# A change to a kernel

A Trainium2 kernel in Tile for eight cores. Each change is traced through the code before it is run; then its result is given, and at the end why.

## The inputs

From the reference program:

~~~python
kernel_name = 'mk_seq_postln_d1_jaxref_r8_3449e5'
~~~

The reference program's inputs, by name, type and shape, before any split over the cores:

~~~text
L0_attn_x: bfloat16 [2, 1024, 256]
L0_attn_Wq: bfloat16 [256, 256]
L0_attn_Wk: bfloat16 [256, 64]
L0_attn_Wv: bfloat16 [256, 64]
L0_attn_Wo: bfloat16 [256, 256]
L0_ffn_router_w: bfloat16 [8, 256]
L0_ffn_gate_up_proj: bfloat16 [8, 256, 1024]
L0_ffn_down_proj: bfloat16 [8, 512, 256]
L0_ffn_shared_gate_w: bfloat16 [256, 512]
L0_ffn_shared_up_w: bfloat16 [256, 512]
L0_ffn_shared_down_w: bfloat16 [512, 256]
~~~

## The kernel

This version passes the check below.

~~~python
from contextlib import ExitStack
import ml_dtypes
import numpy as np
import concourse.bass as bass
import concourse.tile as tile
from concourse import mybir
from concourse.replica_groups import get_cc_xor_peer_info
BF = mybir.dt.bfloat16
F32 = mybir.dt.float32
U32 = mybir.dt.uint32
I32 = mybir.dt.int32
OP = mybir.AluOpType
AF = mybir.ActivationFunctionType
AX = mybir.AxisListType
ET = mybir.EngineType
SLOPES = [2.0 ** (-0.5 * (i + 1)) for i in range(4)]
PAIRS = [
    [(0, 0, 128), (1, 0, 128)],
    [(2, 0, 128), (3, 0, 128)],
    [(1, 1, 128), (0, 1, 96)],
    [(2, 1, 128), (3, 1, 128)],
    [(3, 2, 128), (2, 2, 64)],
]
CAP = 64
QK2 = 6300.0
def input_shard_spec():
    return {"L0_attn_x": ("core_a", None, None)}
def _bf(a):
    return a.astype(ml_dtypes.bfloat16).astype(np.float64)
def _consts():
    c = np.zeros((8, 128, 32), np.float32)
    p = np.arange(128, dtype=np.float64)
    c[:, :, 0] = (np.arange(8) % 4 != 0).astype(np.float32)[:, None]
    c[:, :, 1] = 256.0 * (np.arange(8) % 4)[:, None] + p
    c[:, :, 2] = 1e-5
    c[:, :, 5:7] = -0.5
    c[:, :, 8:16] = 8.0 - np.arange(8)
    for g in range(4):
        c[:, 32 * g + 16 : 32 * g + 18, 3:5] = 1.0
        c[:, 32 * g + 18, 4] = -512.0 * SLOPES[g]
        c[:, 32 * g : 32 * g + 16, 16 + g] = 1.0
    return c
def _ktab():
    k = np.zeros((128, 512), np.float64)
    col = np.arange(512, dtype=np.float64)
    for g in range(4):
        v = 4.0 * SLOPES[g] * (col - 320)
        k[32 * g + 16] = _bf(v)
        k[32 * g + 17] = v - _bf(v)
        k[32 * g + 18] = 1.0
    return k.astype(ml_dtypes.bfloat16)
class _Slots:
    def __init__(self, pool, places):
        self.pool, self.places, self.n = pool, places, 0
    def tile(self, shape, dtype, name, tag):
        at = self.places[self.n % len(self.places)]
        self.n += 1
        return self.pool.tile(shape, dtype, name=f"{name}{tag}{self.n}", offset=at)
def kernel(tc, ins, outs):
    nc = tc.nc
    x = ins["L0_attn_x"]
    out = outs[0]
    V, S, G, T = nc.vector, nc.scalar, nc.gpsimd, nc.tensor
    cdram = nc.inline_tensor(_consts(), name="kconst")
    kdram = nc.inline_tensor(_ktab(), name="kbias")
    with ExitStack() as stack:
        P = stack.enter_context(tc.sbuf_pool(name="sb", bufs=1))
        W = stack.enter_context(tc.sbuf_pool(name="wk", bufs=3))
        PP = stack.enter_context(tc.psum_pool(name="ps", bufs=1))
        PS, PO, PM = _Slots(PP, (0, 4096)), _Slots(PP, (8192, 10240)), _Slots(PP, (12288, 14336))
        stack.enter_context(tc.manual_schedule(engines={ET.PE, ET.Activation, ET.DVE, ET.Pool, ET.SP}))
        wq = P.tile([128, 2, 256], BF, name="wq")
        wk = P.tile([128, 2, 64], BF, name="wk")
        wv = P.tile([128, 2, 64], BF, name="wv")
        wo = P.tile([128, 2, 256], BF, name="wo")
        rw = P.tile([8, 256], BF, name="rw")
        sgw = P.tile([128, 2, 512], BF, name="sgw")
        suw = P.tile([128, 2, 512], BF, name="suw")
        sdw = P.tile([128, 4, 256], BF, name="sdw")
        gu = P.tile([128, 8, 2, 1024], BF, name="gu")
        dn = P.tile([128, 8, 4, 256], BF, name="dn")
        xo = P.tile([128, 2, 256], BF, name="xo")
        xh = P.tile([128, 2, 256], BF, name="xh")
        cst = P.tile([128, 32], F32, name="cst")
        ktab = P.tile([128, 512], BF, name="ktab")
        kn = lambda ap: ap.rearrange("(n p) d -> p n d", p=128)
        nc.scalar.dma_start(out=wk[:], in_=kn(ins["L0_attn_Wk"]))
        nc.scalar.dma_start(out=wq[:], in_=kn(ins["L0_attn_Wq"]))
        nc.scalar.dma_start(out=ktab[:], in_=kdram[:, :])
        S.preload_act_table_set("exp_and_others")
        pid_sp = nc.sync.partition_id()
        r_sp = nc.sync.snap(pid_sp % 4)
        nc.sync.dma_start(out=xo[:], in_=kn(x[0, bass.ds(r_sp * 256, 256), :]))
        nc.sync.dma_start(out=cst[:], in_=cdram[bass.ds(pid_sp, 1)].rearrange("o p f -> (o p) f"))
        nc.sync.dma_start(out=xh[:], in_=kn(x[0, bass.ds(((r_sp + 3) % 4) * 256, 256), :]))
        nc.sync.dma_start(out=wv[:], in_=kn(ins["L0_attn_Wv"]))
        nc.sync.dma_start(out=wo[:], in_=kn(ins["L0_attn_Wo"]))
        nc.sync.dma_start(out=rw[:], in_=ins["L0_ffn_router_w"][:, :])
        nc.sync.dma_start(out=sgw[:], in_=kn(ins["L0_ffn_shared_gate_w"]))
        nc.sync.dma_start(out=suw[:], in_=kn(ins["L0_ffn_shared_up_w"]))
        nc.sync.dma_start(out=sdw[:], in_=kn(ins["L0_ffn_shared_down_w"]))
        for e in range(8):
            nc.sync.dma_start(out=gu[:, e], in_=kn(ins["L0_ffn_gate_up_proj"][e]))
            nc.sync.dma_start(out=dn[:, e], in_=kn(ins["L0_ffn_down_proj"][e]))
        ident = P.tile([128, 128], BF, name="ident")
        tri = P.tile([128, 128], BF, name="tri")
        upx = P.tile([128, 128], BF, name="upx")
        onesb = P.tile([128, 128], BF, name="onesb")
        G.memset(onesb[:], 1.0)
        G.affine_select(out=ident[:], in_=onesb[:], pattern=[[-1, 128]], compare_op=OP.is_equal, fill=0.0, base=0, channel_multiplier=1)
        G.affine_select(out=upx[:], in_=onesb[:], pattern=[[1, 128]], compare_op=OP.is_gt, fill=0.0, base=0, channel_multiplier=-1)
        G.affine_select(out=tri[:], in_=onesb[:], pattern=[[1, 128]], compare_op=OP.is_ge, fill=0.0, base=0, channel_multiplier=-1)
        io512 = P.tile([128, 512], BF, name="io512")
        G.iota(io512[:], pattern=[[1, 512]], base=-256, channel_multiplier=0, allow_small_or_imprecise_dtypes=True)
        eoff = P.tile([128, 8], BF, name="eoff")
        G.iota(eoff[:], pattern=[[CAP, 8]], base=-256, channel_multiplier=0, allow_small_or_imprecise_dtypes=True)
        junk = P.tile([128, 512], BF, name="junk")
        wqp = P.tile([128, 2, 4, 4, 32], BF, name="wqp")
        wkp = P.tile([128, 2, 4, 32], BF, name="wkp")
        wva = P.tile([128, 2, 4, 17], BF, name="wva")
        xT = P.tile([128, 2, 512], BF, name="xT")
        V.memset(junk[:].bitcast(U32), 0)
        V.memset(wkp[:].rearrange("p k g d -> p (k g d)").bitcast(U32), 0)
        V.memset(wqp[:].rearrange("p k j g d -> p (k j g d)").bitcast(U32), 0)
        V.memset(wva[:], 0.0)
        def warm(n, w=512):
            jp = PM.tile([128, 512], F32, name="jp", tag="m")
            for _ in range(n):
                T.matmul(jp[:, 0:w], onesb[:], junk[:, 0:w], start=True, stop=True)
        warm(7)
        V.tensor_copy(wkp[:, :, :, 0:16], wk[:].rearrange("p k (g d) -> p k g d", g=4))
        for k in range(2):
            V.tensor_copy(wqp[:, k, :, :, 0:16], wq[:, k, :].rearrange("p (g j d) -> p j g d", g=4, j=4))
        tps = []
        for xx in (xo, xh):
            tp = PO.tile([128, 2, 256], BF, name="tp", tag="o")
            for h in range(2):
                for n in range(2):
                    T.transpose(tp[:, h, n * 128 : n * 128 + 128], xx[:, n, h * 128 : h * 128 + 128], ident[:])
            tps.append(tp)
        V.tensor_copy(xT[:, :, 256:512], tps[0][:])
        S.copy(xT[:, :, 0:256], tps[1][:])
        kO = P.tile([128, 256], BF, name="kO")
        kH = P.tile([128, 256], BF, name="kH")
        qT = [P.tile([128, 4, 128], BF, name=f"qT{t}") for t in range(2)]
        def k_proj(pool, tag, lo):
            kps = pool.tile([128, 256], F32, name="kps", tag=tag)
            for k in range(2):
                T.matmul(kps[:], wkp[:, k].rearrange("p g d -> p (g d)"), xT[:, k, lo : lo + 256], start=k == 0, stop=k == 1)
            return kps
        def q_proj(pool, tag, t):
            qps = pool.tile([128, 4, 128], F32, name="qps", tag=tag)
            for j in range(4):
                for k in range(2):
                    T.matmul(qps[:, j, :], wqp[:, k, j].rearrange("p g d -> p (g d)"), xT[:, k, 256 + 128 * t : 384 + 128 * t], start=k == 0, stop=k == 1)
            return qps
        kps = k_proj(PM, "m", 256)
        V.tensor_tensor(kO[:], kps[:], ktab[:, 256:512], OP.add)
        qps = q_proj(PM, "m", 0)
        S.activation(qT[0][:], qps[:], AF.Identity, bias=cst[:, 3:4])
        rwT = P.tile([128, 2, 8], BF, name="rwT")
        rwc = P.tile([128, 2, 8], F32, name="rwc")
        rwp = P.tile([128, 2, 2, 8], BF, name="rwp")
        woT = P.tile([128, 2, 256], BF, name="woT")
        wrp = P.tile([128, 2, 2, 8], BF, name="wrp")
        def router_weights():
            rtp = PM.tile([128, 2, 8], BF, name="rtp", tag="m")
            for k in range(2):
                T.transpose(rtp[:, k, :], rw[:, k * 128 : k * 128 + 128], ident[0:8, 0:8])
            V.tensor_copy(rwT[:], rtp[:])
            wtp = PM.tile([128, 2, 256], BF, name="wtp", tag="m")
            for h in range(2):
                for n in range(2):
                    T.transpose(wtp[:, h, n * 128 : n * 128 + 128], wo[:, n, h * 128 : h * 128 + 128], ident[:])
            V.tensor_copy(woT[:], wtp[:])
            yield
            swp = PM.tile([128, 8], F32, name="swp", tag="m")
            for k in range(2):
                T.matmul(swp[:], onesb[:], rwT[:, k, :], start=k == 0, stop=k == 1)
            for k in range(2):
                V.scalar_tensor_tensor(rwc[:, k, :], swp[:], -1.0 / 256.0, rwT[:, k, :], OP.mult, OP.add)
            V.tensor_copy(rwp[:, 0], rwc[:])
            V.tensor_tensor(rwp[:, 1], rwc[:], rwp[:, 0], OP.subtract)
            yield
            wrs = PM.tile([128, 2, 8], F32, name="wrs", tag="m")
            for n in range(2):
                for h in range(2):
                    for w in range(2):
                        T.matmul(wrs[:, n, :], woT[:, h, n * 128 : n * 128 + 128], rwp[:, w, h, :], start=h + w == 0, stop=h + w == 2)
            V.tensor_copy(wrp[:, 0], wrs[:])
            V.tensor_tensor(wrp[:, 1], wrs[:], wrp[:, 0], OP.subtract)
            yield
        rwg = router_weights()
        kps = k_proj(PO, "o", 0)
        V.tensor_tensor(kH[:], kps[:], ktab[:, 0:256], OP.add)
        pts = {}
        first = [True, True]
        o = []
        o_bank = []
        vaH = P.tile([128, 2, 4, 17], BF, name="vaH")
        vaO = P.tile([128, 2, 4, 17], BF, name="vaO")
        G.memset(vaO[:], 1.0)
        G.tensor_copy(vaH[:], cst[:, 0:1, None, None].to_broadcast([128, 2, 4, 17]))
        def s_step(u):
            t, pr = divmod(u, 5)
            s = PS.tile([128, 1024], F32, name="s", tag="s")
            w = 0
            for g, d, nq in PAIRS[pr]:
                kb = 2 + t - d
                kk = (kH, kO)[kb // 2][32 * g : 32 * g + 32, (kb % 2) * 128 : (kb % 2) * 128 + 128]
                T.matmul(s[:, w : w + 4 * nq], kk, qT[t][32 * g : 32 * g + 32, :, 0:nq], start=True, stop=True)
                w += 4 * nq
            pt = W.tile([128, 1024], BF, name="pt", bufs=5)
            S.activation(pt[:, 0:w], s[:, 0:w], AF.Exp, scale=0.25)
            pts[u] = pt
        def mask(u):
            pv = pts[u][:].rearrange("p (n q) -> p n q", n=8)
            V.tensor_tensor(pv, pv, tri[:, None, :].to_broadcast([128, 8, 128]), OP.mult)
        def av_step(u):
            t, pr = divmod(u, 5)
            w = 0
            for g, d, nq in PAIRS[pr]:
                for j in range(4):
                    T.matmul(o[t][0:nq, 4 * g + j, :], pts[u][:, w : w + nq], (vaH, vaO)[(2 + t - d) // 2][:, (t - d) % 2, g, :], start=first[t], stop=pr == 4, skip_group_check=True)
                    first[t] = False
                    w += nq
        s_step(0)
        s_step(1)
        V.tensor_copy(wva[:, :, :, 0:16], wv[:].rearrange("p k (g d) -> p k g d", g=4))
        next(rwg)
        vps = PM.tile([128, 4, 4, 17], F32, name="vps", tag="m")
        for b in (2, 3, 0, 1):
            for k in range(2):
                T.matmul(vps[:, b].rearrange("p g d -> p (g d)"), xT[:, k, 128 * b : 128 * b + 128], wva[:, k].rearrange("p g d -> p (g d)"), start=k == 0, stop=k == 1)
        V.tensor_copy(vaO[:, :, :, 0:16], vps[:, 2:4, :, 0:16])
        s_step(2)
        qps = q_proj(PO, "o", 1)
        o_bank.append(PO.tile([128, 512], F32, name="o0", tag="o"))
        o.append(o_bank[0][:, 0:272].rearrange("p (h d) -> p h d", h=16))
        mask(0)
        V.tensor_scalar(qT[1][:], qps[:], cst[:, 4:5], None, OP.add)
        mask(1)
        V.tensor_scalar(vaH[:, :, :, 0:16], vps[:, 0:2, :, 0:16], cst[:, 0:1], None, OP.mult)
        o_bank.append(PO.tile([128, 512], F32, name="o1", tag="o"))
        o.append(o_bank[1][:, 0:272].rearrange("p (h d) -> p h d", h=16))
        strips = P.tile([128, 4], BF, name="strips")
        sqq = P.tile([128, 2, 512], BF, name="sqq")
        sqk = P.tile([128, 256], BF, name="sqk")
        G.tensor_copy(strips[:], cst[:, 16:20])
        G.tensor_tensor(sqk[:], kO[:], kO[:], OP.mult)
        for t in range(2):
            qf = qT[t][:].rearrange("p j q -> p (j q)")
            G.tensor_tensor(sqq[:, t, :], qf, qf, OP.mult)
        ev = [P.tile([128, 8, 256], BF, name=f"ev{t}") for t in range(2)]
        kall = P.tile([1, 8, 1], F32, name="kall")
        cc = stack.enter_context(
            tc.collective(replica_groups=[list(range(8))], shared_outs=[ev[0][:], ev[1][:], kall[:]], sems=7)
        )
        def logits_x(lg, t):
            for w in range(2):
                for k in range(2):
                    T.matmul(lg, xT[:, k, 256 + 128 * t : 384 + 128 * t], rwp[:, w, k, :], start=w + k == 0, stop=False)
        def logits_o(lg, oT):
            for w in range(2):
                for k in range(2):
                    T.matmul(lg, oT[:, k, :], wrp[:, w, k, :], start=False, stop=w + k == 2)
        st = P.tile([128, 2, V.BN_STATS_DIM], F32, name="st")
        mv = P.tile([128, 2, V.BN_AGGR_DIM], F32, name="mv")
        rs = [P.tile([128, 1], F32, name=f"rs{t}") for t in range(2)]
        nb = P.tile([128, 1], F32, name="nb")
        mx = [P.tile([128, 1], F32, name=f"mx{t}") for t in range(2)]
        mlg = [P.tile([128, 1], F32, name=f"mlg{t}") for t in range(2)]
        sc = [P.tile([128, 1], F32, name=f"sc{t}") for t in range(2)]
        oh = [P.tile([128, 8], BF, name=f"oh{t}") for t in range(2)]
        pos = [P.tile([128, 1], F32, name=f"pos{t}") for t in range(2)]
        pj = [P.tile([128, 8], F32, name=f"pj{t}") for t in range(2)]
        pm = [P.tile([128, 512], BF, name=f"pm{t}") for t in range(2)]
        x1b = [P.tile([128, 256], BF, name=f"x1b{t}") for t in range(2)]
        x1s = [P.tile([128, 256], BF, name=f"x1s{t}") for t in range(2)]
        x1T = [P.tile([128, 2, 128], BF, name=f"x1T{t}") for t in range(2)]
        rec = [P.tile([128, 16], F32, name=f"rec{t}") for t in range(2)]
        on = [P.tile([128, 16, 16], BF, name=f"on{t}") for t in range(2)]
        oT = [P.tile([128, 2, 128], BF, name=f"oT{t}") for t in range(2)]
        lgs, yps = {}, {}
        def rstd(dst, var):
            V.tensor_scalar(var, var, 1e-5, None, OP.add)
            G.tensor_tensor(dst, var, cst[:, 5:6], OP.pow)
        def c_norm(t):
            V.reciprocal(rec[t][:], o[t][:, :, 16])
            V.tensor_tensor(on[t][:], o[t][:, :, 0:16], rec[t][:, :, None].to_broadcast([128, 16, 16]), OP.mult)
        def c_lgx(t):
            lgs[t] = PM.tile([128, 8], F32, name="lg", tag="m")
            logits_x(lgs[t][:], t)
        def c_res(t):
            yps[t] = PO.tile([128, 256], F32, name=f"yps{t}", tag="o")
            T.matmul(yps[t][:], ident[:], xo[:, t, :], start=True, stop=False)
        def c_T(t):
            otp = PM.tile([128, 2, 128], BF, name="otp", tag="m")
            onf = on[t][:].rearrange("p h d -> p (h d)")
            for k in range(2):
                T.transpose(otp[:, k, :], onf[:, k * 128 : k * 128 + 128], ident[:])
            V.tensor_copy(oT[t][:], otp[:])
        def c_mm(t):
            logits_o(lgs[t][:], oT[t])
            for k in range(2):
                T.matmul(yps[t][:], oT[t][:, k, :], wo[:, k, :], start=False, stop=k == 1)
            V.tensor_reduce(mx[t][:], lgs[t][:], AX.X, OP.max)
            V.tensor_tensor(oh[t][:], lgs[t][:], mx[t][:].to_broadcast([128, 8]), OP.is_ge)
            V.bn_stats(st[:, t, :], yps[t][:])
            V.tensor_scalar(mlg[t][:], mx[t][:], 0.5, None, OP.mult)
            V.bn_aggr(mv[:, t, :], st[:, t, :])
            rstd(rs[t][:], mv[:, t, 1:2])
        pres = {}
        def c_pre(t):
            pres[t] = PM.tile([128, 8], F32, name="pre", tag="m")
            T.matmul(pres[t][:], onesb[0:1, :], eoff[0:1, :], start=True, stop=False)
            if t:
                T.matmul(pres[t][:], onesb[:], oh[0][:], start=False, stop=False)
            T.matmul(pres[t][:], upx[:], oh[t][:], start=False, stop=True)
        def c_pj(t):
            V.scalar_tensor_tensor(pj[t][:], pres[t][:], 1.0, oh[t][:], OP.mult, OP.mult, accum_out=pos[t][:])
        def c_pm(t):
            V.tensor_scalar(pm[t][:], io512[:], pos[t][:], None, OP.is_equal)
        def c_x1b(t):
            if t:
                V.tensor_scalar(x1b[t][:], yps[t][:], mv[:, t, 0:1], rs[t][:], OP.subtract, OP.mult)
            else:
                V.scalar_tensor_tensor(nb[:], mv[:, t, 0:1], -1.0, rs[t][:], OP.mult, OP.mult)
                S.activation(x1b[t][:], yps[t][:], AF.Identity, bias=nb[:], scale=rs[t][:])
        def c_x1s(t):
            V.tensor_scalar(sc[t][:], sc[t][:], 0.5, 0.5, OP.mult, OP.add)
            V.tensor_scalar(x1s[t][:], x1b[t][:], sc[t][:], None, OP.mult)
        def c_tanh(t):
            S.activation(sc[t][:], mlg[t][:], AF.Tanh, scale=rs[t][:])
        def c_x1T(t):
            xtp = PM.tile([128, 2, 128], BF, name="xtp", tag="m") if t else xtp0
            for k in range(2):
                T.transpose(xtp[:, k, :], x1b[t][:, k * 128 : k * 128 + 128], ident[:])
            S.copy(x1T[t][:], xtp[:])
        BANK = (0, 2048, 4096, 6144)
        shg, shu, sg, sa = {}, {}, {}, {}
        def sh_mm(t, name, w, bank, fs=range(4), into=None):
            ps = into or PP.tile([128, 4, 128], F32, name=f"{name}{t}", offset=BANK[bank])
            for f in fs:
                for k in range(2):
                    T.matmul(ps[:, f, :], w[:, k, f * 128 : f * 128 + 128], x1T[t][:, k, :], start=k == 0, stop=k == 1)
            return ps
        def sh_silu(t):
            sg[t] = W.tile([128, 4, 128], BF, name="sg")
            sa[t] = W.tile([128, 4, 128], BF, name="sa")
            S.activation(sg[t][:], shg[t][:], AF.Silu)
        def sh_mul(t):
            V.tensor_tensor(sa[t][:], shu[t][:], sg[t][:], OP.mult)
        ops = {}
        def sh_down(t):
            ops[t] = PO.tile([128, 256], F32, name=f"ops{t}", tag="o")
            T.matmul(ops[t][:], ident[:], x1b[t][:], start=True, stop=False, skip_group_check=True)
            for f in range(4):
                T.matmul(ops[t][:], sa[t][:, f, :], sdw[:, f, :], start=False, stop=False, skip_group_check=True)
        pmT = [P.tile([128, 4, 128], BF, name=f"pmT{t}") for t in range(2)]
        def pm_T(t, eng):
            ptp = PM.tile([128, 4, 128], BF, name="ptp", tag="m")
            for c in range(4):
                T.transpose(ptp[:, c, :], pm[t][:, c * 128 : c * 128 + 128], ident[:])
            eng(pmT[t][:], ptp[:])
        ys = [P.tile([128, 256], BF, name=f"ys{c}") for c in range(4)]
        eas = {}
        xsA = P.tile([128, 2, 128], BF, name="xsA")
        xsB = P.tile([128, 2, 384], BF, name="xsB")
        def gu_step(e, bank):
            gp = PM.tile([128, 2, 4, CAP], F32, name=f"gp{e}", tag="m") if bank is None else PP.tile([128, 2, 4, CAP], F32, name=f"gp{e}", offset=BANK[bank])
            for c in range(8):
                for k in range(2):
                    xk = xsA[:, k, e * CAP : e * CAP + CAP] if e < 2 else xsB[:, k, e * CAP - 128 : e * CAP - 64]
                    T.matmul(gp[:, c // 4, c % 4, :], gu[:, e, k, c * 128 : c * 128 + 128], xk, start=k == 0, stop=k == 1)
            eg = W.tile([128, 4, CAP], BF, name="eg")
            eas[e] = W.tile([128, 4, CAP], BF, name="ea", bufs=8)
            S.activation(eg[:], gp[:, 0], AF.Silu)
            V.tensor_tensor(eas[e][:], gp[:, 1], eg[:], OP.mult)
        def dn_step(pr, copy=S.copy):
            yp = PM.tile([128, 256], F32, name="yp", tag="m")
            for f in range(4):
                for el in range(2):
                    T.matmul(yp[el * 64 : el * 64 + 64, :], eas[2 * pr + el][:, f, :], dn[:, 2 * pr + el, f, :], start=f == 0, stop=f == 3, skip_group_check=True)
            copy(ys[pr][:], yp[:])
        def comb(c, t):
            T.matmul(ops[t][:], pmT[t][:, c, :], ys[c][:], start=False, stop=c == 3, skip_group_check=True)
        def fill_o(n, t=1):
            for _ in range(n):
                T.matmul(o_bank[t][:, 272:512], onesb[:], junk[:, 0:240], start=first[t], stop=False, skip_group_check=True)
        s_step(3)
        av_step(0)
        fill_o(3, 0)
        next(rwg)
        s_step(4)
        fill_o(1, 0)
        av_step(1)
        s_step(5)
        av_step(2)
        s_step(6)
        fill_o(2, 0)
        av_step(3)
        next(rwg)
        av_step(4)
        c_norm(0)
        mask(5)
        s_step(7)
        fill_o(2)
        c_lgx(0)
        s_step(8)
        c_T(0)
        c_res(0)
        mask(6)
        fill_o(2)
        c_mm(0)
        s_step(9)
        fill_o(1)
        av_step(5)
        fill_o(2)
        av_step(6)
        av_step(7)
        c_pre(0)
        c_x1b(0)
        c_tanh(0)
        c_pj(0)
        av_step(8)
        fill_o(1)
        av_step(9)
        xtp0 = PP.tile([128, 2, 128], BF, name="xtp0", offset=BANK[0])
        xps = PP.tile([128, 2, 512], F32, name="xps", offset=BANK[2])
        def fill(n):
            for _ in range(n):
                T.matmul(xps[:, 0, :], onesb[:], junk[:], start=True, stop=True)
        c_norm(1)
        fill(1)
        c_x1T(0)
        S.preload_act_table_set("silu_and_others")
        c_pm(0)
        c_lgx(1)
        fill(1)
        c_T(1)
        c_res(1)
        c_x1s(0)
        shg[0] = sh_mm(0, "shg", sgw, 1, (0, 1))
        c_mm(1)
        sh_mm(0, "shg", sgw, 1, (2, 3), shg[0])
        sh_silu(0)
        c_pre(1)
        c_pj(1)
        shu[0] = sh_mm(0, "shu", suw, 0)
        c_pm(1)
        sh_mul(0)
        for k in range(2):
            T.matmul(xps[:, k, :], x1s[0][:, k * 128 : k * 128 + 128], pm[0][:], start=True, stop=False)
        c_tanh(1)
        pm_T(0, S.copy)
        c_x1b(1)
        c_x1s(1)
        sh_down(0)
        c_x1T(1)
        pm_T(1, S.copy)
        for k in range(2):
            T.matmul(xps[:, k, :], x1s[1][:, k * 128 : k * 128 + 128], pm[1][:], start=False, stop=True)
        V.tensor_copy(xsA[:], xps[:, :, 0:128])
        S.copy(xsB[:], xps[:, :, 128:512])
        shg[1] = sh_mm(1, "shg", sgw, 1)
        gu_step(0, 0)
        sh_silu(1)
        gu_step(1, None)
        nps = PM.tile([128, 10, 4], F32, name="nps", tag="m")
        for t in range(2):
            for j in range(4):
                T.matmul(nps[:, 4 * t + j, :], sqq[:, t, j * 128 : j * 128 + 128], strips[:], start=True, stop=True)
            T.matmul(nps[:, 8 + t, :], sqk[:, 128 * t : 128 * t + 128], strips[:], start=True, stop=True)
        gm = P.tile([128, 2], BF, name="gm")
        V.tensor_reduce(gm[:, 0:1], nps[:, 0:8, :], AX.XY, OP.max)
        V.tensor_reduce(gm[:, 1:2], nps[:, 8:10, :], AX.XY, OP.max)
        shu[1] = sh_mm(1, "shu", suw, 3)
        sh_mul(1)
        gu_step(2, 1)
        gu_step(3, 0)
        sh_down(1)
        gu_step(4, 2)
        gu_step(5, 3)
        gtp = PM.tile([1, 512], F32, name="gtp", tag="m")
        for i in range(2):
            T.matmul(gtp[:, i * 128 : i * 128 + 128], gm[:, i : i + 1], ident[:], start=True, stop=True)
        for t in range(2):
            T.matmul(gtp[:, 256:264], onesb[:, 0:1], oh[t][:], start=t == 0, stop=t == 1)
        chk = P.tile([1, 4], F32, name="chk")
        kmx = P.tile([1, 1], F32, name="kmx")
        V.tensor_reduce(kmx[:], gtp[:, 128:256], AX.X, OP.max)
        V.tensor_reduce(chk[:, 0:1], gtp[:, 0:128], AX.X, OP.max)
        V.tensor_reduce(chk[:, 1:2], gtp[:, 256:264], AX.X, OP.max)
        V.tensor_reduce(chk[:, 2:3], gtp[:, 256:264], AX.X, OP.add)
        cc.remote_dma_broadcast_einops(kall[:], kmx[:], remote_sem=cc.sems[6], repeat="R p f -> S p R f")
        cc.wait_inc(cc.sems[6], 16, acquire=[kall[:]])
        km = P.tile([1, 8], F32, name="km")
        oki = P.tile([1, 1], I32, name="oki")
        G.tensor_scalar(km[:], kall[:, :, 0], chk[:, 0:1], QK2, OP.mult, OP.is_le)
        for n in (4, 2, 1):
            G.tensor_tensor(km[:, 0:n], km[:, 0:n], km[:, n : 2 * n], OP.mult)
        G.tensor_scalar(km[:, 1:2], chk[:, 1:2], float(CAP), km[:, 0:1], OP.is_le, OP.mult)
        G.tensor_scalar(oki[:], chk[:, 2:3], 256.0, km[:, 1:2], OP.is_equal, OP.mult)
        dn_step(0)
        dn_step(1)
        gu_step(6, 1)
        gu_step(7, 0)
        S.preload_act_table_set("natural_log_exp_and_others")
        for c in range(2):
            for t in range(2):
                comb(c, t)
        dn_step(2, V.tensor_copy)
        dn_step(3)
        for c in (2, 3):
            for t in range(2):
                comb(c, t)
        okv = nc.values_load(oki[:], min_val=0, max_val=1)
        def slow():
            xf = P.tile([128, 8, 256], BF, name="xf")
            xTf = P.tile([128, 2, 1024], BF, name="xTf")
            vf = P.tile([128, 8, 64], BF, name="vf")
            nc.sync.dma_start(out=xf[:], in_=kn(x[0]))
            for n in range(8):
                tp = PM.tile([128, 2, 128], BF, name="tpf", tag="m")
                for k in range(2):
                    T.transpose(tp[:, k, :], xf[:, n, k * 128 : k * 128 + 128], ident[:])
                V.tensor_copy(xTf[:, :, n * 128 : n * 128 + 128], tp[:])
            kTf = P.tile([128, 1024], BF, name="kTf")
            for c in range(2):
                kp = PM.tile([128, 512], F32, name="kpf", tag="m")
                for k in range(2):
                    T.matmul(kp[:], wkp[:, k].rearrange("p g d -> p (g d)"), xTf[:, k, 512 * c : 512 * c + 512], start=k == 0, stop=k == 1)
                V.tensor_copy(kTf[:, 512 * c : 512 * c + 512], kp[:])
            for n in range(8):
                vp = PM.tile([128, 64], F32, name="vpf", tag="m")
                for k in range(2):
                    T.matmul(vp[:], xTf[:, k, n * 128 : n * 128 + 128], wv[:, k, :], start=k == 0, stop=k == 1)
                V.tensor_copy(vf[:, n, :], vp[:])
            rel = P.tile([128, 1024], F32, name="rel")
            cm = P.tile([128, 1024], F32, name="cm")
            bias = P.tile([128, 1024], F32, name="bias")
            onf = P.tile([128, 2, 256], BF, name="onf")
            S.preload_act_table_set("natural_log_exp_and_others")
            for t in range(2):
                G.iota(rel[:], pattern=[[1, 1024]], base=-128 * t, channel_multiplier=0, allow_small_or_imprecise_dtypes=True)
                V.tensor_scalar(rel[:], rel[:], cst[:, 1:2], None, OP.subtract)
                V.tensor_scalar(cm[:], rel[:], 0.0, -1e30, OP.is_gt, OP.mult)
                for g in range(4):
                    V.scalar_tensor_tensor(bias[:], rel[:], SLOPES[g], cm[:], OP.mult, OP.add)
                    sp = 32 * g
                    for j in range(4):
                        s = PS.tile([128, 1024], F32, name="sf", tag="s")
                        for c in range(2):
                            T.matmul(s[:, 512 * c : 512 * c + 512], qT[t][sp : sp + 16, j, :], kTf[sp : sp + 16, 512 * c : 512 * c + 512], start=True, stop=True)
                        z = W.tile([128, 1024], F32, name="z")
                        m = W.tile([128, 1], F32, name="m")
                        l = W.tile([128, 1], F32, name="l")
                        pe = W.tile([128, 1024], BF, name="pe")
                        pT = W.tile([128, 8, 128], BF, name="pT")
                        V.scalar_tensor_tensor(z[:], s[:], 0.25, bias[:], OP.mult, OP.add)
                        V.tensor_reduce(m[:], z[:], AX.X, OP.max)
                        V.tensor_scalar(m[:], m[:], -1.0, None, OP.mult)
                        S.activation(pe[:], z[:], AF.Exp, bias=m[:], accum_out=l[:])
                        pp = PM.tile([128, 8, 128], BF, name="pp", tag="m")
                        for n in range(8):
                            T.transpose(pp[:, n, :], pe[:, n * 128 : n * 128 + 128], ident[:])
                        S.copy(pT[:], pp[:])
                        oo = PO.tile([128, 16], F32, name="oo", tag="o")
                        for n in range(8):
                            T.matmul(oo[:], pT[:, n, :], vf[:, n, 16 * g : 16 * g + 16], start=n == 0, stop=n == 7)
                        V.reciprocal(l[:], l[:])
                        V.tensor_scalar(onf[:, t, 64 * g + 16 * j : 64 * g + 16 * j + 16], oo[:], l[:], None, OP.mult)
            yf = [PS.tile([128, 256], F32, name=f"yf{t}", tag="s") for t in range(2)]
            oT = W.tile([128, 2, 128], BF, name="oTf")
            lf = P.tile([128, 2, 8], F32, name="lf")
            for t in range(2):
                otp = PM.tile([128, 2, 128], BF, name="otf", tag="m")
                for k in range(2):
                    T.transpose(otp[:, k, :], onf[:, t, k * 128 : k * 128 + 128], ident[:])
                V.tensor_copy(oT[:], otp[:])
                T.matmul(yf[t][:], ident[:], xo[:, t, :], start=True, stop=False)
                for k in range(2):
                    T.matmul(yf[t][:], oT[:, k, :], wo[:, k, :], start=False, stop=k == 1)
                lp = PM.tile([128, 8], F32, name="lp", tag="m")
                logits_x(lp[:], t)
                logits_o(lp[:], oT)
                V.tensor_copy(lf[:, t, :], lp[:])
            mx = P.tile([128, 2, 1], F32, name="mxf")
            mv = P.tile([128, 2, V.BN_AGGR_DIM], F32, name="mvf")
            st = P.tile([128, 2, V.BN_STATS_DIM], F32, name="stf")
            rs = P.tile([128, 2], F32, name="rsf")
            th = P.tile([128, 2], F32, name="thf")
            mlg = P.tile([128, 2], F32, name="mlgf")
            m8 = P.tile([128, 2, 1], F32, name="m8")
            w8 = P.tile([128, 2, 8], F32, name="w8")
            x1f = P.tile([128, 2, 256], BF, name="x1f")
            x1fT = P.tile([128, 2, 256], BF, name="x1fT")
            V.tensor_reduce(mx[:], lf[:], AX.X, OP.max)
            V.tensor_tensor(w8[:], lf[:], mx[:].to_broadcast([128, 2, 8]), OP.is_ge)
            V.tensor_tensor(w8[:], w8[:], cst[:, None, 8:16].to_broadcast([128, 2, 8]), OP.mult)
            V.tensor_reduce(m8[:], w8[:], AX.X, OP.max)
            V.tensor_tensor(w8[:], w8[:], m8[:].to_broadcast([128, 2, 8]), OP.is_equal)
            for t in range(2):
                V.bn_stats(st[:, t, :], yf[t][:])
                V.bn_aggr(mv[:, t, :], st[:, t, :])
            S.activation(rs[:], mv[:, :, 1], AF.Ln, bias=cst[:, 2:3])
            S.activation(rs[:], rs[:], AF.Exp, scale=-0.5)
            V.tensor_tensor(mlg[:], mx[:, :, 0], rs[:], OP.mult)
            S.activation(th[:], mlg[:], AF.Exp, scale=-1.0)
            V.tensor_scalar(th[:], th[:], 1.0, None, OP.add)
            V.reciprocal(th[:], th[:])
            xp = PM.tile([128, 2, 256], BF, name="xpf", tag="m")
            for t in range(2):
                V.tensor_scalar(x1f[:, t, :], yf[t][:], mv[:, t, 0:1], rs[:, t : t + 1], OP.subtract, OP.mult)
                V.tensor_scalar(w8[:, t, :], w8[:, t, :], th[:, t : t + 1], None, OP.mult)
                for k in range(2):
                    T.transpose(xp[:, k, t * 128 : t * 128 + 128], x1f[:, t, k * 128 : k * 128 + 128], ident[:])
            V.tensor_copy(x1fT[:], xp[:])
            S.preload_act_table_set("silu_and_others")
            ow = [PO.tile([128, 256], F32, name=f"ow{t}", tag="o") for t in range(2)]
            for t in range(2):
                T.matmul(ow[t][:], ident[:], x1f[:, t, :], start=True, stop=False, skip_group_check=True)
            for e in range(-1, 8):
                if e < 0:
                    xe = x1fT
                else:
                    xn = W.tile([128, 2, 256], BF, name="xn")
                    xe = W.tile([128, 2, 256], BF, name="xe")
                    xq = PM.tile([128, 2, 256], BF, name="xq", tag="m")
                    for t in range(2):
                        V.tensor_scalar(xn[:, t, :], x1f[:, t, :], w8[:, t, e : e + 1], None, OP.mult)
                        for k in range(2):
                            T.transpose(xq[:, k, t * 128 : t * 128 + 128], xn[:, t, k * 128 : k * 128 + 128], ident[:])
                    V.tensor_copy(xe[:], xq[:])
                for f in range(4):
                    hp = PS.tile([128, 2, 256], F32, name="hp", tag="s")
                    for u in range(2):
                        for k in range(2):
                            w = (sgw, suw)[u][:, k, f * 128 : f * 128 + 128] if e < 0 else gu[:, e, k, 512 * u + 128 * f : 512 * u + 128 * f + 128]
                            T.matmul(hp[:, u, :], w, xe[:, k, :], start=k == 0, stop=k == 1)
                    hg = W.tile([128, 256], BF, name="hg")
                    ha = W.tile([128, 256], BF, name="ha")
                    S.activation(hg[:], hp[:, 0, :], AF.Silu)
                    V.tensor_tensor(ha[:], hp[:, 1, :], hg[:], OP.mult)
                    for t in range(2):
                        T.matmul(ow[t][:], ha[:, t * 128 : t * 128 + 128], sdw[:, f, :] if e < 0 else dn[:, e, f, :], start=False, stop=e == 7 and f == 3, skip_group_check=True)
            S.preload_act_table_set("natural_log_exp_and_others")
            return ow
        x2 = [P.tile([128, 256], BF, name=f"x2{t}") for t in range(2)]
        ov = out[:].flatten_outer_dims().rearrange("(r n p) d -> n p r d", r=8, p=128)
        st2 = P.tile([128, 2, V.BN_STATS_DIM], F32, name="st2")
        mv2 = P.tile([128, 2, V.BN_AGGR_DIM], F32, name="mv2")
        rs2 = P.tile([128, 2], F32, name="rs2")
        nm2 = P.tile([128, 1], F32, name="nm2")
        def ln2(y):
            for t in range(2):
                V.bn_stats(st2[:, t, :], y[t][:])
                V.bn_aggr(mv2[:, t, :], st2[:, t, :])
            G.tensor_scalar(nm2[:], mv2[:, 1, 0:1], -1.0, None, OP.mult)
            for t in range(2):
                S.activation(rs2[:, t : t + 1], mv2[:, t, 1:2], AF.Ln, bias=cst[:, 2:3])
                S.activation(rs2[:, t : t + 1], rs2[:, t : t + 1], AF.Exp, scale=-0.5)
            V.tensor_scalar(x2[0][:], y[0][:], mv2[:, 0, 0:1], rs2[:, 0:1], OP.subtract, OP.mult)
            S.activation(nm2[:], nm2[:], AF.Identity, scale=rs2[:, 1:2])
            S.activation(x2[1][:], y[1][:], AF.Identity, bias=nm2[:], scale=rs2[:, 1:2])
        ln2(ops)
        with tc.If(okv == 0):
            ln2(slow())
        PIECES = [([1], 0), ([2, 3], 0), ([1], 1), ([4, 5, 6, 7], 0), ([2, 3], 1), ([4, 5, 6, 7], 1)]
        for arm in tc.SwitchCoreId([ET.Pool, ET.SP, ET.Activation], n=128):
            r = arm.logical % 8
            peer = lambda q: get_cc_xor_peer_info(arm.logical - r + q, q, node_id_4=arm.node_id_4)
            if r:
                to = peer(r)
                for t in range(2):
                    n = [i for i, (rr, tt) in enumerate(PIECES) if r in rr and t == tt][0]
                    cc.remote_dma(ev[t][:, r, :], x2[t][:], remote_sem=cc.sems[n], pid=to.peer_pid, routing_id=to.peer_routing_id, dma_engine_mask=to.peer_dma_mask)
            else:
                for t in range(2):
                    nc.scalar.dma_start(out=ov[t][:, 0:1], in_=x2[t][:, None, :])
                for n, (rr, t) in enumerate(PIECES):
                    inc = sum(peer(q).peer_dma_mask.bit_count() for q in rr)
                    sl = slice(rr[0], rr[-1] + 1)
                    cc.wait_inc(cc.sems[n], inc, acquire=[ev[t][:, sl, :]])
                    (nc.scalar if n == 2 else nc.sync).dma_start(out=ov[t][:, sl], in_=ev[t][:, sl, :])
~~~

## The check

Each version is built for the chip and then run in the instruction-level simulator with its race detector on. The run must end, and the outputs must be finite and agree with the reference within bounds. A version can fail by a data race, a semaphore race, a deadlock, NaN or inf, wrong values, a read of memory that it has not written, or a refusal by the build. The simulator fills memory that was never written with NaN and refuses most reads of bytes that still belong to an earlier tile. Tile gives a tile its slot at its first write; tiles of one tag take their slots in the order in which the code first writes them, while other ready work may be reordered; a deadlock over slots is found when the kernel is built. The race detector takes semaphore waits and drains, with what follows from them, as order. Queue order serves between TensorE's matmuls and transposes, except in the row-tile case below; on another engine it does not order a compute instruction's write after an earlier compute instruction's read, whatever the distance. It also counts as data races, when nothing orders them, two engines on one PSUM bank and 32-partition quadrant, reads included; two matmuls from different row tiles of one tiling mode into one bank and quadrant; and two Pool instructions in which different Q7 cores both read or both write the same 16 partitions, the cores being counted from each operand's start partition. A wait on an engine's compute instruction covers its earlier compute instructions. Most reads of SBUF or PSUM bytes last written under another tensor's name are refused, padding included.

## Change 1, to the kernel above

~~~diff
--- before.py
+++ after.py
@@ -285,8 +285,9 @@
         def rstd(dst, var):
             V.tensor_scalar(var, var, 1e-5, None, OP.add)
             G.tensor_tensor(dst, var, cst[:, 5:6], OP.pow)
-        def c_norm(t):
+        def c_rec(t):
             V.reciprocal(rec[t][:], o[t][:, :, 16])
+        def c_on(t):
             V.tensor_tensor(on[t][:], o[t][:, :, 0:16], rec[t][:, :, None].to_broadcast([128, 16, 16]), OP.mult)
         def c_lgx(t):
             lgs[t] = PM.tile([128, 8], F32, name="lg", tag="m")
@@ -309,6 +310,7 @@
             V.bn_stats(st[:, t, :], yps[t][:])
             V.tensor_scalar(mlg[t][:], mx[t][:], 0.5, None, OP.mult)
             V.bn_aggr(mv[:, t, :], st[:, t, :])
+        def c_rs(t):
             rstd(rs[t][:], mv[:, t, 1:2])
         pres = {}
         def c_pre(t):
@@ -336,7 +338,7 @@
             xtp = PM.tile([128, 2, 128], BF, name="xtp", tag="m") if t else xtp0
             for k in range(2):
                 T.transpose(xtp[:, k, :], x1b[t][:, k * 128 : k * 128 + 128], ident[:])
-            S.copy(x1T[t][:], xtp[:])
+            (V.tensor_copy if t else S.copy)(x1T[t][:], xtp[:])
         BANK = (0, 2048, 4096, 6144)
         shg, shu, sg, sa = {}, {}, {}, {}
         def sh_mm(t, name, w, bank, fs=range(4), into=None):
@@ -398,75 +400,78 @@
         s_step(5)
         av_step(2)
         s_step(6)
-        fill_o(2, 0)
         av_step(3)
+        fill_o(1, 0)
+        s_step(7)
         next(rwg)
         av_step(4)
-        c_norm(0)
         mask(5)
-        s_step(7)
+        c_rec(0)
+        c_on(0)
         fill_o(2)
         c_lgx(0)
         s_step(8)
+        fill_o(2)
+        mask(6)
+        s_step(9)
+        S.preload_act_table_set("silu_and_others")
         c_T(0)
         c_res(0)
-        mask(6)
+        av_step(5)
         fill_o(2)
         c_mm(0)
-        s_step(9)
-        fill_o(1)
-        av_step(5)
-        fill_o(2)
         av_step(6)
         av_step(7)
-        c_pre(0)
-        c_x1b(0)
-        c_tanh(0)
-        c_pj(0)
         av_step(8)
-        fill_o(1)
+        fill_o(2)
         av_step(9)
         xtp0 = PP.tile([128, 2, 128], BF, name="xtp0", offset=BANK[0])
         xps = PP.tile([128, 2, 512], F32, name="xps", offset=BANK[2])
         def fill(n):
             for _ in range(n):
                 T.matmul(xps[:, 0, :], onesb[:], junk[:], start=True, stop=True)
-        c_norm(1)
+        c_rec(1)
+        c_rs(0)
+        c_on(1)
         fill(1)
-        c_x1T(0)
-        S.preload_act_table_set("silu_and_others")
-        c_pm(0)
         c_lgx(1)
-        fill(1)
+        c_pre(0)
         c_T(1)
         c_res(1)
-        c_x1s(0)
-        shg[0] = sh_mm(0, "shg", sgw, 1, (0, 1))
+        c_x1b(0)
+        c_pj(0)
+        c_tanh(0)
+        fill(1)
         c_mm(1)
-        sh_mm(0, "shg", sgw, 1, (2, 3), shg[0])
-        sh_silu(0)
+        c_x1T(0)
+        fill(1)
+        c_rs(1)
+        c_pm(0)
         c_pre(1)
         c_pj(1)
+        c_pm(1)
+        shg[0] = sh_mm(0, "shg", sgw, 1)
+        sh_silu(0)
+        c_x1s(0)
+        c_tanh(1)
         shu[0] = sh_mm(0, "shu", suw, 0)
-        c_pm(1)
-        sh_mul(0)
+        c_x1b(1)
+        c_x1s(1)
         for k in range(2):
             T.matmul(xps[:, k, :], x1s[0][:, k * 128 : k * 128 + 128], pm[0][:], start=True, stop=False)
-        c_tanh(1)
-        pm_T(0, S.copy)
-        c_x1b(1)
-        c_x1s(1)
-        sh_down(0)
-        c_x1T(1)
-        pm_T(1, S.copy)
         for k in range(2):
             T.matmul(xps[:, k, :], x1s[1][:, k * 128 : k * 128 + 128], pm[1][:], start=False, stop=True)
+        sh_mul(0)
         V.tensor_copy(xsA[:], xps[:, :, 0:128])
         S.copy(xsB[:], xps[:, :, 128:512])
+        pm_T(0, S.copy)
+        c_x1T(1)
+        gu_step(0, 0)
+        sh_down(0)
+        gu_step(1, None)
+        pm_T(1, S.copy)
         shg[1] = sh_mm(1, "shg", sgw, 1)
-        gu_step(0, 0)
         sh_silu(1)
-        gu_step(1, None)
         nps = PM.tile([128, 10, 4], F32, name="nps", tag="m")
         for t in range(2):
             for j in range(4):
~~~

### Trace

1. The diff, hunk by hunk.
 - `c_norm` is split into `c_rec` (writes `rec[t]`, reads o's column 16) and `c_on` (writes `on[t]`).
 - `rstd` leaves `c_mm` and becomes `c_rs(t)`; it touches `mv[:, t, 1:2]` and `rs[t]`.
 - `c_x1T(1)` evacuates `xtp` by VectorE instead of ScalarE.
 - The main sequence is reordered: s_steps 7 to 9 (PS slots, `pt` bufs=5), the fills into `o_bank`, the silu preload, then `c_lgx(1)`, `c_pre(0)`, `c_T(1)` (pool PM), `c_res(1)` (PO), and the tail with `xps`, `shg`, `shu`, `ptp`, `gp0`, `gp1`.

2. New names and moved reads. `c_rec(0); c_on(0)` come before `c_T(0)`, and `c_rec(1); c_on(1)` before `c_T(1)`. `c_rs(0)` follows `c_mm(0)`, which writes `mv[:, 0]`, and precedes `c_x1b(0)` and `c_tanh(0)`. `c_rs(1)` comes after `c_mm(1)` and before `c_tanh(1)` and `c_x1b(1)`. VectorE may read bf16 `xtp` in PSUM and write SBUF, so the `V.tensor_copy` is legal. All of these close.

3. Score tiles. s_step(u) takes PS offset 0 for even u and 4096 for odd u. s_step(7) follows s_step(5)'s exp in code order, and s_step(9) follows s_step(7)'s. For `pt` with five buffers, pt7 reuses pt2 (`av_step(2)` is earlier), pt8 reuses pt3 and pt9 reuses pt4; `av_step(3)` and `av_step(4)` precede them. `mask(5)` and `mask(6)` precede `av_step(5)` and `av_step(6)`. This closes.

4. Activation table. `S.preload_act_table_set("silu_and_others")` now follows s_step(9), the last Exp of the fast front. Tanh for t=0 then runs under the silu set. The old code already ran `c_tanh(1)` after that preload, with Silu next, so Tanh has to be found in that set or a load is placed; the Trainium skill's "ScalarE: Activation LUTs" says the back end puts a load before each activation that needs one. No fault is shown.

5. PO, places 8192 and 10240. In order: tp, tp, kps, qps, o0 (fifth, 8192), o1 (sixth, 10240), yps0 (8192), yps1 (10240), ops0 (8192), ops1 (10240). `c_res(0)` writes yps0 after `c_on(0)` and the last `fill_o(1, 0)`. `c_res(1)` writes yps1 after `c_on(1)`, and all fills of `o_bank[1]` precede `av_step(9)`. `sh_down(0)` follows `c_x1b(0)`, the last reader of yps0. This closes.

6. PM, places A=12288 and B=14336, handed out by `at = self.places[self.n % len(self.places)]`. Calls so far: jp 1 A, kps 2 B, qps 3 A, rtp 4 B, wtp 5 A, vps 6 B, swp 7 A, wrs 8 B. Then lg0 is 9 A and otp0 is 10 B.
 Old order afterwards: pre0 11 A, lg1 12 B, otp1 13 A, pre1 14 B. There lg1 and otp1 are neighbours, in different places, and pre0 is finished by `c_pj(0)` before otp1.

7. New order: after `c_mm(0)` come `c_lgx(1)`, `c_pre(0)`, `c_T(1)`, `c_res(1)`, and later `c_mm(1)`. So lg1 is 11 A, pre0 is 12 B, otp1 is 13 A. Does any other PM call fall between them and shift the parity? `fill(1)` writes `xps`, a PP tile at 4096, and `c_x1T(0)` uses `xtp0`, also from PP and later. None does; the third rwg step (wrs) is earlier. Hence otp1 has the same 2 KiB bank at 12288 as lg1.

8. Is lg1 finished when otp1 is first written? lg1 receives `logits_x(lgs[t][:], t)` in `c_lgx(1)`, with `stop=False`. Its remaining accessors are in `c_mm(1)`: `logits_o(lgs[t][:], oT[t])`, then the `tensor_reduce` into `mx[1]` and the `is_ge` into `oh[1]`. All come after `c_T(1)`.
 otp1's first write is `T.transpose(otp[:, k, :], ...)`, so it needs lg1 released, and a release depends on every accessor of the tile. `logits_o` for t=1 reads `oT[1]`, which `V.tensor_copy(oT[t][:], otp[:])` makes from otp1.
 The cycle is otp1's slot → lg1's release → logits_o(1) → oT[1] → otp1. Moreover, the TensorE order is fixed by `manual_schedule` with ET.PE in it, so `logits_o` is queued behind the transposes that wait.

9. Could the write simply go through, turning this into another fault? Both tiles carry explicit offsets in one pool, and a tile gets its place at first write, when the place must be free. The place is held by a live tile with later accessors, so the builder finds no order. Neither reordering elsewhere nor a different engine choice breaks the cycle, because it is also a data dependence.

10. The remaining PM calls up to nps: pre1 14 B after `c_pj(0)`, ptp0 15 A, xtp1 16 B after `c_pj(1)`, gp1 17 A, ptp1 18 B, nps 19 A. Each predecessor's readers come first.

11. Fixed banks: `xtp0` at 0 is read by `c_x1T(0)` before shu0 is written at 0; `sh_mul(0)` reads shu0 before `gu_step(0, 0)`; shg0 at 2048 is read by `sh_silu(0)` before shg1. `xps` accumulation starts per k in separate banks, with both pm tiles written earlier. These close.

12. Weighing: the one fault is the PM collision of lg1 and otp1. It is certain on every schedule and met at build, ahead of any value. The forecast is a slot deadlock between `c_T(1)` and `c_mm(1)`.

Verdict before the run: it deadlocks (chance of passing: 3 in 100).

### Result

The version deadlocked.

~~~text
concourse.bass_interp.DeadlockException: Deadlock detected!
Tile otpm13_516 (needed by I-517, InstMatmult from kernel.py::302) is waiting for a slot of tag 'offset=12288 bytes=2048 bufs=1 align_bytes=32' of pool 'ps' (bufs=1); all of that tag's slots are held by lgm11_508.
If the tiles on a line above must be live at the same time, raise bufs= for their tag or give some of them another tag.
If tiles on the same bytes must be live at the same time, give one of them other bytes, for example with offset= or a larger ring window.
Core 0, ins I-518, InstMatmult from kernel.py::302 deadlocked waiting for instruction I-517, InstMatmult from kernel.py::302 to start in instruction I-518
Core 0, ins I-519, InstTensorCopy from kernel.py::303 deadlocked waiting for instruction I-518, InstMatmult from kernel.py::302 to complete in instruction I-519
Core 0, ins I-519, InstTensorCopy from kernel.py::303 deadlocked waiting for instruction I-517, InstMatmult from kernel.py::302 to complete in instruction I-519
Core 0, ins I-521, InstMatmult from kernel.py::297 deadlocked waiting for instruction I-518, InstMatmult from kernel.py::302 to start in instruction I-521
Core 0, ins I-522, InstTensorScalarPtr from kernel.py::330 deadlocked waiting for instruction I-519, InstTensorCopy from kernel.py::303 to start in instruction I-522
Core 0, ins I-523, InstActivation from kernel.py::331 deadlocked waiting for instruction I-522, InstTensorScalarPtr from kernel.py::330 to complete in instruction I-523
Core 0, ins I-524, InstTensorScalarPtr from kernel.py::323 deadlocked waiting for instruction I-522, InstTensorScalarPtr from kernel.py::330 to start in instruction I-524
Core 0, ins I-525, InstActivation from kernel.py::336 deadlocked waiting for instruction I-523, InstActivation from kernel.py::331 to start in instruction I-525
Core 0, ins I-526, InstMatmult from kernel.py::432 deadlocked waiting for instruction I-521, InstMatmult from kernel.py::297 to start in instruction I-526
[cut]
~~~

## Trying a fix

Steps 7 and 8 found it: otpm13_516 is otp1, lgm11_508 is lg1, both at offset 12288, and I-517 is the first transpose of `c_T(1)`. The repair must give lg1 the other place and finish pre0, whose place otp1 then takes, before `c_T(1)`.

~~~diff
--- before.py
+++ after.py
@@ -435,10 +435,10 @@
         c_on(1)
         fill(1)
+        c_pre(0)
         c_lgx(1)
-        c_pre(0)
+        c_pj(0)
         c_T(1)
         c_res(1)
         c_x1b(0)
-        c_pj(0)
         c_tanh(0)
         fill(1)
~~~

pre0 becomes call 11 at 12288, lg1 call 12 at 14336, otp1 call 13 at 12288. `c_pj(0)` reads pre0 ahead of the otp1 copy in VectorE's queue, so both places come free in order; lg0 and otp0 are finished earlier. From pre1, call 14, the count is unchanged. No bytes are added. The remaining risk is a fault further down the reordered tail that the deadlock hid, but the slots recounted there all close. Chance of passing: 90 in 100.

The patched version passed the check.

The pass bears out the exchanged places and the earlier `c_pj(0)`; no run tested either move alone, and the patched version was not run on a chip. The patch cures the fault. It gives up the change's order of `c_lgx(1)` before `c_pre(0)`, and otp1's transposes now wait for `c_pj(0)`, as before the change. Lg1 did not have to change places, though the text before the run says so. By the code, `c_pre(0)` and `c_pj(0)` could instead move behind `c_mm(1)`, ahead of `c_pm(0)`: lg1 would keep 12288, otp1 would take 14336, and pre0 would take 12288 after lg1's last use. That variant was not run.

## Why change 1 failed

The rule is one tile at a time on the same bytes: a later tile's first write waits for the last use of the earlier one. That the places are shared comes from the offsets in the code. Before the change two things protected these lines: `c_lgx(1)` and `c_T(1)` made neighbouring `PM` calls, and `c_pj(0)` had already finished with the place that `c_T(1)` takes.

On a chip. The build stops while the instructions are being ordered, so no program exists and nothing reaches a chip.

The trace in hindsight. Steps 6 to 8 decided it: the count of `PM` calls, the parity, and the chain through `oT[1]`. The numbers recount correctly. Step 4 leaves open whether the silu set holds Tanh or a load is placed; the patched version keeps that order, and its run shows no fault there in the simulator.

To carry over. When tiles take their places in rotation by call count, recount the places after adding, removing or moving a call, and check for each place that the earlier tile's last use can run before the next tile's first write, without needing anything made from that next tile.
